# A change to a kernel

A Trainium2 kernel in raw Bass. Each change is traced through the code before it is run; then its result is given, and at the end why.

## The inputs

The reference program's inputs, by name, type and shape:

~~~text
x: float32 [12500, 128]
src: int32 [412500]
dst: int32 [412500]
edge_attr_64: float32 [412500, 64]
L0_gnn_W_in: float32 [128, 128]
L0_gnn_b_in: float32 [128]
L0_gnn_W_out: float32 [128, 128]
L0_gnn_b_out: float32 [128]
L0_gnn_w_ih: float32 [384, 256]
L0_gnn_w_hh: float32 [384, 128]
L0_gnn_b_ih: float32 [384]
L0_gnn_b_hh: float32 [384]
L1_gnn_W1: float32 [320, 128]
L1_gnn_b1: float32 [128]
L1_gnn_W2: float32 [128, 128]
L1_gnn_b2: float32 [128]
L1_gnn_Wa: float32 [64, 1]
L1_gnn_ba: float32 [1]
~~~

## The kernel

This version passes the check below. Parts that the changes do not touch are left out, as marked.

~~~python
import concourse.bass as bass
from concourse import mybir
import numpy as np
F32 = mybir.dt.float32
I32 = mybir.dt.int32
BF16 = mybir.dt.bfloat16
ALU = mybir.AluOpType
ACT = mybir.ActivationFunctionType
AXX = mybir.AxisListType.X
P = 128
N, D, E, BOND = 12500, 128, 412500, 64
NB = -(-N // P)
NPAD = NB * P
LAST = N - (NB - 1) * P
HU, HV = 13, 8
BK = HU * HV
# ... lines 17 to 20 left out
HALF = RING // 2
QUAD = 4
# ... lines 23 to 25 left out
SG = 27
SCOLS = P * SG
assert SCOLS >= SLOTS + RING
HS = SLOTS // 2
SIDE = HS * P
# ... lines 31 to 39 left out
QPS = 5
QSTEPS = HS // HALF
# ... lines 42 to 47 left out
MIX = 16
assert MIX >= HALF + QPS and (QSTEPS + 1) * MIX <= S_COLS
HC, CG = 110, 5
# ... lines 51 to 55 left out
HEAD = 2
# ... lines 57 to 73 left out
TRIO = 3
assert SG % TRIO == 0 and TRIO * P <= 512
GRPS = 4
DEEP = GRPS * HALF
LOOK = 2 * GRPS
# ... lines 79 to 81 left out
class Chain:
    def __init__(self, engine, sem):
        self.engine, self.sem, self.base, self.turn, self.per, self.n = engine, sem, 0, 0, 0, 0
    def loop(self, turn, per):
        self.turn, self.per, self.n = turn, per, 0
    def end(self, turns):
        assert self.n == self.per, (self.n, self.per)
        self.base += turns * self.per
        self.turn, self.per, self.n = 0, 0, 0
# ... lines 91 to 98 left out
    def wait(self, mark=None):
# ... lines 100 to 107 left out
class Core:
    def __init__(self, nc, ins, out):
# ... lines 110 to 118 left out
        self.before = sb("before", [P, P], BF16)
        self.after = sb("after", [P, P], BF16)
        self.ident_b = sb("ident_b", [P, P], BF16)
        self.ones = sb("ones", [P, P], BF16)
        self.ones_f = sb("ones_f", [P, P])
# ... lines 124 to 141 left out
        self.sum_out = self.p3_flat[:, 0:(NB + 1) * (D + 1)].rearrange("p (b d) -> p b d", d=D + 1)
        self.spare = self.p3_flat[:, (NB + 1) * (D + 1):(NB + 1) * XW]
        self.bank = [nc.alloc_psum_tensor(f"bank{n}", [P, 512], F32) for n in range(8)]
# ... lines 145 to 149 left out
        self.edges = [dram("edges_a", [SIDE_ROWS + P, REC]), dram("edges_b", [SIDE_ROWS + P, REC])]
# ... lines 151 to 169 left out
    def sem(self, name):
        self.stage_sems.append(self.nc.alloc_semaphore(name))
        return self.stage_sems[-1]
# ... lines 173 to 180 left out
def load_constants_and_count(c):
# ... lines 182 to 191 left out
    after = scratch[:, 7000:7000 + TT // 2].bitcast(BF16)
# ... lines 193 to 207 left out
    with nc.Block() as block:
# ... lines 209 to 250 left out
        def _(pool):
            pool.memset(raw[:, 1, TT:TT + 1], (1 << 30)).then_inc(s_fill, 1)
            pool.memset(c.ones[:, :], 1.0).then_inc(s_z, 1)
            pool.memset(c.ones_f[:, :], 1.0).then_inc(s_z, 1)
            pool.memset(c.part(spare + REC + D, 8), 0.0).then_inc(s_z, 1)
            pool.memset(c.zeros_b[:, :], 0.0).then_inc(s_z, 1)
            pool.memset(c.acc[:, :, :], 0.0).then_inc(c.s_acc0, 1)
            pool.wait_ge(c.s_acc0, 1)
# ... lines 259 to 299 left out
        def _(pe):
# ... lines 301 to 304 left out
            with pe.Fori(0, HSTEPS // 2) as i:
                for n in range(2):
                    pe.wait_ge(s_dig, 4 * i + 2 * n + 2)
                    for t in range(0, HC, CG):
                        last = nc.tensor.matmul(cross, us[n][:, t:t + CG, :].rearrange("p t d -> p (t d)"),
# ... lines 310 to 315 left out
            for t in range(CG):
                last = nc.tensor.matmul(counts, c.ident[0:CG * HU, t * HU:(t + 1) * HU],
# ... lines 318 to 321 left out
def make_slot_tables(c, jobs, label, scratch):
# ... lines 323 to 331 left out
    with nc.Block() as block:
        @block.sync
        def _(sp):
            for k, (row, slotno, tables, col, limit, shift_by) in enumerate(jobs):
                sg = slotno.shape[1]
                if k:
                    sp.wait_ge(s_made, 4 * k)
                sp.dma_start(cnt, c.cnt_dram[row:row + 1, :].to_broadcast([P, BK])).then_inc(s_in, 16)
                sp.wait_ge(s_made, 4 * k + 4)
                sp.dma_start(c.run_dram[row:row + 1, :], rest[0:1, :]).then_inc(s_out, 16)
                made = (part(576, sg).bitcast(I32), part(640, sg).bitcast(I32), part(512, sg).bitcast(BF16)[:, 0:sg])
                for table, values in zip(tables, made):
                    sp.dma_start(table[:, col:col + P * sg].rearrange("o (p s) -> (o p) s", p=P),
                                 values).then_inc(s_out, 16)
            sp.wait_ge(s_out, 64 * len(jobs))
        @block.vector
        def _(dve):
            step = Chain(dve, s_step)
            step.link(nc.vector.memset(zero, 0.0))
            for k, (row, slotno, tables, col, limit, shift_by) in enumerate(jobs):
# ... lines 352 to 354 left out
                starts, blocks = part(576, sg).bitcast(I32), part(640, sg).bitcast(I32)
# ... lines 356 to 378 left out
S_STARTS, S_BLOCKS, D_STARTS, D_BLOCKS = 0, 32, 64, 96
# ... lines 380 to 400 left out
        def _(sp):
            sp.dma_start(run, c.run_dram[0:1, 0:NB].to_broadcast([TP, NB])).then_inc(s_run, 16)
            sp.wait_ge(s_run, 16)
# ... lines 404 to 427 left out
        def _(pe):
            unsorted = nc.tensor.value_load(c.flag[0:1, 0:1], min_val=0, max_val=E)
            with pe.If(unsorted > 0):
                with pe.Fori(0, TU) as i:
                    for k in range(PT):
                        pe.wait_ge(s_h, i * PT + k + 1)
                        pe.wait_ge(s_pos, i * PT + k)
                        nc.tensor.matmul(ranks, c.before[0:TP, 0:TP], hot, start=True, stop=True)
                        nc.tensor.matmul(totals, c.ones[0:TP, 0:TP], hot, start=True, stop=True).then_inc(s_rank, 1)
# ... lines 437 to 458 left out
def slot_values(c, engine, row, first, n, most=None):
    if most is None:
        most = {S_STARTS: SIDE, D_STARTS: E}.get(row, NB)
    return c.nc.values_load_multi_w_load_instructions(
        c.tab[row:row + 1, bass.ds(first, n)], engines=(engine,), min_val=0, max_val=most,
        skip_runtime_bounds_check_because="make_slot_tables clamps them")[1]
def list_ids_by_slot(c):
# ... lines 466 to 469 left out
    STEPS, W = SG // TRIO, TRIO * P
    area = lambda first, words: c.p3_flat[:, first:first + words]
    starts = area(0, SG).bitcast(I32)
    blocks = area(64, SCOLS // 2).bitcast(BF16)
# ... lines 474 to 490 left out
    with nc.Block() as block:
# ... lines 492 to 508 left out
        def _(pool):
            pool.wait_ge(s_tab, 48)
            for t in range(STEPS):
                if t >= 2:
                    pool.wait_ge(s_cast, t - 1)
                for j in range(TRIO):
                    pool.indirect_dma_start(
                        out=raw[t % 2][:, j * 2 * P:(j + 1) * 2 * P], out_offset=None, in_=runs,
                        in_offset=bass.IndirectOffsetOnAxis(ap=starts[:, t * TRIO + j:t * TRIO + j + 1], axis=0),
                    ).then_inc(s_raw[t % 2], 16)
# ... lines 519 to 558 left out
        def _(pe):
            for t in range(STEPS):
                pe.wait_ge(s_cast, t + 1)
                if t >= 2:
                    pe.wait_ge(s_made, 2 * (t - 1))
                for j in range(TRIO):
                    for k in range(2):
                        last = nc.tensor.transpose(turned[k][t % 2][:, j * P:(j + 1) * P], ids[t % 2][:, j, k, :], c.ident)
                last.then_inc(s_turned, 1)
        @block.scalar
        def _(act):
            for t in range(STEPS):
                act.wait_ge(s_turned, t + 1)
                if t >= 2:
                    act.wait_ge(s_out[t % 2], 16 * (t // 2))
                nc.scalar.copy(lists[t % 2][:, :, DST, :], grouped(turned[1][t % 2])).then_inc(s_dst, 1)
def sum_in_first(c):
    nc = c.nc
    s_tab, s_ready, s_zero, s_go = c.sem("p_tables"), c.sem("p_iota"), c.sem("p_zeroed"), c.sem("p_go")
    s_ids, s_g = c.sems("p_ids_in", LOOK), c.sems("p_gathered", DEEP)
# ... lines 579 to 583 left out
    W = D + 1
    IN_BANKS = ((0, 3), (3, 6), (6, HALF))
    NI, ADDED_0 = len(IN_BANKS), 2 * HALF
    TURNS_P = B_GROUP // LOOK
    gath = c.part(0, DEEP * W).rearrange("p (k r) -> p k r", k=DEEP)
# ... lines 589 to 607 left out
    with nc.Block() as block:
        @block.sync
        def _(sp):
            def load_ids(u, g):
                sp.dma_start(ids[g][:, GATHER:BUCKET + 1, :].rearrange("p f k -> p (f k)"),
                             c.slots_d[:, bass.ds(u, 1), GATHER * HALF:(BUCKET + 1) * HALF]
                             .rearrange("p o w -> p (o w)")).then_inc(s_ids[g], 16)
                sp.dma_start(ids[g][:, BUCKET + 1, :],
                             c.slots_d[:, bass.ds(u + B_GROUP, 1), BUCKET * HALF:(BUCKET + 1) * HALF]
                             .rearrange("p o w -> p (o w)")).then_inc(s_ids[g], 16)
# ... lines 618 to 637 left out
        def _(dve):
            nc.vector.tensor_copy(c.iota_p, c.iota).then_inc(s_ready, 1)
            nc.vector.memset(gath[:, :, D:W], 1.0).then_inc(s_zero, 1)
            nc.vector.memset(c.p3_x[:, NB - 1:NB + 1, :], 0.0).then_inc(s_zero, 1)
            nc.vector.memset(none, 0.0).then_inc(s_zero, 1)
            dve.wait_ge(s_zero, 3)
            dve.wait_ge(s_ready, 1)
            def mark(i, g, ahead=0):
                u = i * LOOK + (LOOK * ahead + g)
                dve.wait_ge(s_ids[g], 32 * i + (32 * ahead + 32))
# ... lines 648 to 655 left out
            def turn(i):
                for g in range(LOOK):
                    u = i * LOOK + g
                    mark(i, (g + 1) % LOOK, ahead=(g + 1) // LOOK)
                    blocks = slot_values(c, mybir.EngineType.DVE, D_BLOCKS, u * HALF, HALF)
                    for r, (a, b) in enumerate(IN_BANKS):
                        dve.wait_ge(s_agg, u * NI + (GRPS * NI + r + 1))
                        for k in range(a, b):
                            to = c.acc[:, bass.ds(blocks[k], 1), :].rearrange("p o d -> p (o d)")
                            dve.wait_ge(s_acc, u * HALF + (k + ADDED_0))
                            nc.vector.tensor_tensor(to, sums[g % 2][r][:, (k - a) * W:(k - a + 1) * W], to,
                                                    ALU.add).then_inc(s_acc, 1)
                    nc.vector.tensor_copy(kept[:, :, bass.ds(u * HALF, HALF)], counted[g % 2]).then_inc(s_kept, 1)
# ... lines 669 to 692 left out
        def _(act):
            act.wait_ge(s_zero, 3)
            act.dma_start(c.p3_x[:, 0:NB - 1, :], c.ins["x"][0:(NB - 1) * P, :].rearrange("(b p) d -> p b d", p=P)).then_inc(s_x, 16)
            act.dma_start(c.p3_x[0:LAST, NB - 1, :], c.ins["x"][(NB - 1) * P:N, :]).then_inc(s_x, 16)
            act.dma_start(c.x_pad[0:N, :], c.ins["x"]).then_inc(c.s_xpad, 16)
            aside = nc.scalar.value_load(c.flag[0:1, 1:2], min_val=0, max_val=E + P)
            for k in range(COPIES):
                rows_k = E // COPIES
                into = c.bond_d[bass.ds(aside + k * rows_k, rows_k), :]
                act.dma_start(into.rearrange("(s a r) b -> a s (r b)", s=STRIPES, r=PACKET),
                              c.ins["bond"][k * rows_k:(k + 1) * rows_k, :].rearrange(
                                  "(s a r) b -> a s (r b)", s=STRIPES, r=PACKET)).then_inc(c.s_copy[k], 16)
            act.wait_ge(s_x, 32)
            act.wait_ge(c.s_xpad, 16)
        @block.gpsimd
        def _(pool):
            pool.wait_ge(s_zero, 3)
            with pool.Fori(0, TURNS_P) as i:
                for g in range(LOOK):
                    u = i * LOOK + g
                    pool.wait_ge(s_ids[g], 32 * i + 32)
                    pool.wait_ge(s_agg, u * NI + NI)
                    pool.sem_inc(s_go, 1)
                    for k in range(HALF):
                        at = g % GRPS * HALF + k
                        pool.indirect_dma_start(
                            out=gath[:, at, 0:D], out_offset=None, in_=c.ins["x"],
                            in_offset=bass.IndirectOffsetOnAxis(ap=ids[g][:, GATHER, k:k + 1].bitcast(I32), axis=0),
                        ).then_inc(s_g[at], 16)
        @block.tensor
        def _(pe):
            pe.sem_inc(s_kept, 2)
            pe.sem_inc(s_agg, GRPS * NI)
            pe.sem_inc(s_acc, ADDED_0)
            pe.wait_ge(s_zero, 3)
# ... lines 728 to 734 left out
            with pe.Fori(0, TURNS_P) as i:
                for g in range(LOOK):
                    u = i * LOOK + g
                    pe.wait_ge(s_hot, u + 1)
                    for r, (a, b) in enumerate(IN_BANKS):
# ... lines 740 to 742 left out
                        for k in range(a, b):
                            at = g % GRPS * HALF + k
                            pe.wait_ge(s_g[at], 32 * i + 16 * (g // GRPS + 1))
                            last = nc.tensor.matmul(sums[g % 2][r][:, (k - a) * W:(k - a + 1) * W], hot[g % 2][:, k, :],
                                                    gath[:, at, :], start=True, stop=True)
                        last.then_inc(s_agg, 1)
# ... lines 749 to 752 left out
            for j in range(-(-TILES // SAME)):
# ... lines 754 to 756 left out
                for t in range(a, b):
                    last = nc.tensor.transpose(c.bank[j % 2][:, (t - a) * BK:(t - a + 1) * BK], tiles[:, t * P:(t + 1) * P],
                                               c.ident[0:BK, 0:BK])
                last.then_inc(s_turned, 1)
def sort_records(c):
# ... lines 762 to 808 left out
    with nc.Block() as block:
        @block.sync
        def _(sp):
            mixed = c.tab[S_BLOCKS:S_BLOCKS + 1, 0:(QSTEPS + 1) * MIX].rearrange("o (u m) -> o u m", m=MIX)
            def load_ids(t, n):
                sp.dma_start(ids[n].rearrange("p g f k -> p g (f k)"),
                             c.slots_d[:, bass.ds(t * GRPS, GRPS), BUCKET * HALF:PLANES * HALF]).then_inc(s_ids[n], 16)
            def load_rows(u, n):
                sp.dma_start(row_w[n][:, :, 0:ROW],
                             c.slot_rows_d[0:1, bass.ds(u * (HALF * ROW) + AHEAD_R * ROW, HALF * ROW)]
                             .rearrange("o (k w) -> o k w", w=ROW).to_broadcast([P, HALF, ROW])).then_inc(s_row[n], 16)
            def load_bonds(u, q):
                starts = slot_values(c, mybir.EngineType.SP, D_STARTS, u * HALF, QUAD)
                for k, start in zip(range(QUAD * q, QUAD * (q + 1)), starts):
                    sp.dma_start(rec[:, k, HEAD:IDS], c.bond_d[bass.ds(start, P), :]).then_inc(s_bond[q], 16)
            load_ids(0, 0)
# ... lines 825 to 834 left out
            sp.dma_start(mixed[:, 0:QSTEPS, 0:HALF],
# ... lines 836 to 838 left out
            for part in range(SPARTS):
                if part:
                    sp.wait_ge(c.s_copy[part + 1], 16)
                with sp.Fori(part * (TURNS_R // SPARTS), (part + 1) * (TURNS_R // SPARTS)) as i:
                    for g in range(LOOK):
                        u = i * LOOK + g
                        sp.wait_ge(s_sc[2 * (g % GRPS)], i * (2 * QUAD * 16) + g // GRPS * (QUAD * 16))
                        load_bonds(u, 2 * (g % GRPS))
                        sp.wait_ge(s_hot, u * 4 + 12)
                        load_rows(u + 2, g % 2)
                        if g % GRPS == 2:
                            sp.wait_ge(s_xv, i * (2 * LONG) + (g // GRPS * 2 * QUADS + XV_0))
                            load_ids(i * 2 + (g // GRPS + 1), (g // GRPS + 1) % 2)
            for n in range(2):
                sp.wait_ge(s_ids[n], 16 * (TURNS_R + (1 if n == 0 else 0)))
                sp.wait_ge(s_row[n], 16 * (GRPS * TURNS_R + 1))
# ... lines 855 to 861 left out
            with nc.allow_non_contiguous_dma(reason="five of sixteen"):
                sp.dma_start(mixed[:, 0:QSTEPS, HALF:HALF + QPS],
                             c.q_tables[1][:, 0:QSTEPS * QPS].rearrange("o (u k) -> o u k", k=QPS)).then_inc(s_tab, 16)
# ... lines 865 to 867 left out
        def _(dve):
# ... lines 869 to 876 left out
            def mark(n, to):
                for k in range(0, HALF, 2):
                    nc.vector.tensor_scalar(hot_t[to][:, k:k + 2, :], locals_[n][:, k:k + 2, :], index, None,
                                            ALU.is_equal).then_inc(s_hot, 1)
            def locate(i, g):
                u, n, t = i * LOOK + g, g % 2, g // GRPS
                dve.wait_ge(s_ids[t], 16 * i + 16)
                if g % GRPS == 0:
# ... lines 885 to 887 left out
                own = [bucket_f[:, g % GRPS * HALF + k:g % GRPS * HALF + k + 1] for k in range(HALF)]
# ... lines 889 to 891 left out
                dve.wait_ge(s_row[n], (16 * GRPS) * i + 16 * (g // 2 + 1))
# ... lines 893 to 911 left out
            with dve.Fori(0, TURNS_R) as i:
                for g in range(LOOK):
                    locate(i, g)
                    dve.wait_ge(s_x, (i * LOOK + g) * 2 + (X_0 - 2))
                    mark(g % 2, (g + 2) % GRPS)
            for n in range(2):
                dve.wait_ge(s_row[n], 16 * (GRPS * TURNS_R + 1))
# ... lines 919 to 925 left out
            for s in range(2):
# ... lines 927 to 936 left out
                starts, blocks, nodes = quads[s]
                nc.vector.tensor_scalar(starts, shift, float(SIDE), None, ALU.min).then_inc(s_made, 1)
                nc.vector.tensor_scalar(blocks, past, float(NB), None, ALU.min).then_inc(s_made, 1)
# ... lines 940 to 942 left out
        def _(pe):
            pe.sem_inc(s_x, X_0)
            pe.sem_inc(s_xv, XV_0)
            pe.wait_ge(s_first, 4)
            def find(i, g, h):
                blocks = slot_values(c, mybir.EngineType.PE, D_BLOCKS, i * (LOOK * HALF) + (HALF * g + QUAD * h), QUAD)
                q = (2 * g + h) % QUADS
                pe.wait_ge(s_xv, i * (2 * LONG) + (2 * (2 * g + h) + 2))
                for j in range(QUAD):
                    x = c.p3_x[:, bass.ds(blocks[j], 1), :].rearrange("p o d -> p (o d)")
                    last = nc.tensor.matmul(found[q][:, j, :], hot_t[g % GRPS][:, QUAD * h + j, :], x, start=True, stop=True,
                                            skip_group_check=True)
                last.then_inc(s_x, 1)
            with pe.Fori(0, TURNS_R) as i:
# ... lines 957 to 961 left out
        def _(act):
            act.wait_ge(s_first, 4)
            def load_bonds(u, q):
                starts = slot_values(c, mybir.EngineType.Activation, D_STARTS, u * HALF + QUAD, QUAD)
                for k, start in zip(range(QUAD * q, QUAD * (q + 1)), starts):
                    act.dma_start(rec[:, k, HEAD:IDS], c.bond_d[bass.ds(start, P), :]).then_inc(s_bond[q], 16)
            def fill(i, g, h):
                q, t = (2 * g + h) % QUADS, g // GRPS
# ... lines 970 to 972 left out
                nc.scalar.copy(both, ids[t][:, g % GRPS, 1:3, QUAD * h:QUAD * (h + 1)]
# ... lines 974 to 980 left out
            for part in range(SPARTS):
                if part:
                    act.wait_ge(c.s_copy[part + 1], 16)
                with act.Fori(part * (TURNS_R // SPARTS), (part + 1) * (TURNS_R // SPARTS)) as i:
                    for g in range(LOOK):
                        if g % GRPS == 0:
                            act.wait_ge(s_ids[g // GRPS], 16 * i + 16)
                        for h in range(2):
                            fill(i, g, h)
                        q = 2 * ((g + 2) % GRPS) + 1
                        act.wait_ge(s_sc[q], i * (2 * QUAD * 16) + (g + 2) // GRPS * (QUAD * 16))
# ... lines 992 to 995 left out
        def _(pool):
            pool.wait_ge(s_first, 4)
            for s in range(2):
                with pool.Fori(s * (TURNS_R // 2), (s + 1) * (TURNS_R // 2)) as i:
                    for n in range(LONG):
                        q = n % QUADS
                        pool.wait_ge(s_pos, i * LONG + (n + 1))
                        pool.wait_ge(s_xv, i * (2 * LONG) + (XV_0 + 2 * n + 2))
                        pool.sem_inc(s_go, 1)
                        for k in range(QUAD * q, QUAD * (q + 1)):
                            pool.indirect_dma_start(
                                out=c.edges[s], out_offset=bass.IndirectOffsetOnAxis(ap=pos[:, k:k + 1], axis=0),
                                in_=rec[:, k, :], in_offset=None).then_inc(s_sc[q], 16)
            for q in range(QUADS):
                pool.wait_ge(s_sc[q], QUAD * 16 * 2 * TURNS_R)
def sum_rest(c):
    nc = c.nc
    s_zero, s_step, s_go = c.sem("s_zeroed"), c.sem("s_steps"), c.sem("s_go")
    TURN_V, s_loc = 4, c.sems("s_locals_in", 4)
    s_ids, s_win, s_g = c.sems("s_ids_in", LOOK), c.sems("s_windows_in", 4), c.sems("s_gathered", DEEP)
# ... lines 1016 to 1025 stand in the diff
    hot_in = c.part(top, 2 * HALF * P).rearrange("p (k b) -> p k b", k=2 * HALF)
    top += 2 * HALF * P
    hot_out = c.part(top, 2 * QPS * QW * P).rearrange("p (k b) -> p k b", k=2 * QPS * QW)
    assert top + 2 * QPS * QW * P <= RINGW
    win = c.spare[:, 0:2 * QPS * QW * WIN].rearrange("p (j k r) -> p j k r", j=2 * QPS, k=QW)
    top = 2 * QPS * QW * WIN
    far = c.spare[:, top:top + (DEEP - NEAR) * W].rearrange("p (k r) -> p k r", k=DEEP - NEAR)
    assert top + (DEEP - NEAR) * W <= (NB + 1) * (XW - D - 1)
    gath = [near[:, k, :] for k in range(NEAR)] + [far[:, k, :] for k in range(DEEP - NEAR)]
    lo_out = c.small[:, 24:24 + QPS * QW]
    ids = [c.small[:, 128 + n * HALF:128 + (n + 1) * HALF] for n in range(LOOK)]
    local = [c.small[:, 256 + n * HALF:256 + (n + 1) * HALF] for n in range(TURN_V)]
    out_bank = [c.bank[0:2], c.bank[2:4]]
    in_bank = c.bank[4:7]
    with nc.Block() as block:
        @block.sync
        def _(sp):
            def load_ids(u, g):
                sp.dma_start(ids[g], c.slots_d[:, bass.ds(u + B_GROUP, 1), GATHER * HALF:(GATHER + 1) * HALF]
                             .rearrange("p o w -> p (o w)")).then_inc(s_ids[g], 16)
            def load_locals(u, n):
                sp.dma_start(local[n], c.slots_d[:, bass.ds(u + B_GROUP, 1), LOCAL * HALF:(LOCAL + 1) * HALF]
                             .rearrange("p o w -> p (o w)")).then_inc(s_loc[n], 16)
            def load_windows(u, g, edges):
                starts = slot_values(c, mybir.EngineType.SP, S_STARTS, u * QPS, QPS)
                for h, (a, b) in enumerate(OUT_BANKS):
                    sp.wait_ge(s_agg_out, u * NO + (h + 1))
                    for j in range(a, b):
                        sp.dma_start(win[:, g * QPS + j, :, :],
                                     edges[bass.ds(starts[j], QUADROWS), IDS:REC].rearrange("(p k) r -> p k r", k=QW)
# ... lines 1056 to 1086 stand in the diff
                nc.vector.tensor_tensor(hot_in[:, a:b, :], local[g].unsqueeze(2).to_broadcast([P, HALF, P]),
                                        c.iota_p.unsqueeze(1).to_broadcast([P, HALF, P]), ALU.is_equal).then_inc(s_hot_in, 1)
            def prepare_out(i, g, h, ahead=0):
                a, b = OUT_BANKS[h]
                first = g % 2 * QPS
                lo = lo_out[:, a * QW:b * QW]
                dve.wait_ge(s_win[2 * (g % 2) + h], i * (8 * TURN_V * (b - a)) + 16 * (b - a) * (TURN_V // 2 * ahead + g // 2 + 1))
                step.link(nc.vector.tensor_tensor(
                    lo.rearrange("p (j k) -> p j k", k=QW), win[:, first + a:first + b, :, 0],
                    c.blk_s[:, bass.ds(i * (TURN_V * QPS) + ((g + TURN_V * ahead) * QPS + a), b - a)]
                    .unsqueeze(2).to_broadcast([P, b - a, QW]), ALU.subtract))
                nc.vector.tensor_tensor(hot_out[:, (first + a) * QW:(first + b) * QW, :],
                                        lo.unsqueeze(2).to_broadcast([P, (b - a) * QW, P]),
                                        c.iota_p.unsqueeze(1).to_broadcast([P, (b - a) * QW, P]),
                                        ALU.is_equal).then_inc(s_hot_out, 1)
            def add_in(u, blocks):
                for r, (a, b) in enumerate(IN_BANKS):
                    dve.wait_ge(s_agg_in, u * NI + (IN_0 + r + 1))
                    for k in range(a, b):
                        to = c.acc[:, bass.ds(blocks[k], 1), :].rearrange("p o d -> p (o d)")
                        dve.wait_ge(s_acc_in, u * HALF + (ADDED_IN_0 + k))
                        nc.vector.tensor_tensor(to, in_bank[r][:, (k - a) * W:(k - a + 1) * W], to,
                                                ALU.add).then_inc(s_acc_in, 1)
            def add_out(u, g, blocks):
# ... lines 1111 to 1140 stand in the diff
                    for r, (a, b) in enumerate(IN_BANKS):
                        pool.wait_ge(s_agg_in, i * (LOOK * NI) + (NI * g + r + 1))
                        pool.sem_inc(s_go, 1)
                        for k in range(a, b):
                            at = g % GRPS * HALF + k
                            pool.indirect_dma_start(
                                out=gath[at][:, 0:D], out_offset=None, in_=c.ins["x"],
                                in_offset=bass.IndirectOffsetOnAxis(ap=ids[g][:, k:k + 1].bitcast(I32), axis=0),
                            ).then_inc(s_g[at], 16)
        @block.tensor
        def _(pe):
            pe.sem_inc(s_agg_in, IN_0)
# ... lines 1153 to 1159 stand in the diff
                    pe.wait_ge(s_acc_out, u * QPS + b)
                    for j in range(a, b):
                        at = g % 2 * QPS + j
                        for k in range(QW):
                            last = nc.tensor.matmul(out_bank[g % 2][h][:, (j - a) * W:(j - a + 1) * W],
                                                    hot_out[:, at * QW + k, :], win[:, at, k, 2:2 + W],
# ... lines 1166 to 1185 stand in the diff
                                                 c.sem("n_tables_made"), c.sem("n_tables_out"))
    s_in, s_step, s_t, s_tc = c.sems("n_in", XSLOTS), c.sem("n_steps"), c.sem("n_transposed"), c.sem("n_copied")
    s_zero, s_col, s_fold, s_folded = c.sem("n_zeroed"), c.sem("n_bias_in"), c.sem("n_folds"), c.sem("n_folds_copied")
    s_bias, s_biases, s_rc, s_mean = c.sem("n_bias_pieces"), c.sems("n_bias_rows", 3), c.sem("n_counts"), c.sem("n_means")
    s_gate, s_sig, s_pre, s_tanh = c.sem("n_gates"), c.sem("n_sig"), c.sem("n_pre"), c.sem("n_tanh")
    s_y, s_var, s_std, s_h, s_ht, s_htc = c.sem("n_y"), c.sem("n_var"), c.sem("n_std"), c.sem("n_h"), c.sem("n_ht"), c.sem("n_htc")
    s_pq, s_high, s_q, s_rem, s_mid, s_low = (c.sem("n_pq"), c.sem("n_p_high"), c.sem("n_q_copied"), c.sem("n_p_rest"),
                                              c.sem("n_p_mid"), c.sem("n_p_low"))
    s_hout, s_qout = c.sems("n_h_out", 2), c.sems("n_q_out", 2)
    W = D + 1
    top = [0]
    def place(words, part=P, dt=F32):
        top[0] += words
        return c.part(top[0] - words, words)[0:part, :].bitcast(dt)
    xs = [place(D) for _ in range(XSLOTS)]
    m_in, m_out = ([place(D) for _ in range(2)] for _ in range(2))
    m_t = [place(3 * P) for _ in range(2)]
    has_t = [place(P // 2, 9, BF16) for _ in range(2)]
    rz = [place(2 * D) for _ in range(2)]
# ... lines 1205 to 1217 left out
    assert top[0] <= RINGW
# ... lines 1219 to 1228 left out
    assert side[0] <= (NB + 1) * (XW - D - 1)
    FOUR = 4
# ... lines 1231 to 1233 left out
    blocks = lambda g: range(FOUR * g, min(FOUR * (g + 1), NB))
    upto = lambda g: min(FOUR * (g + 1), NB)
    size = lambda g: D * len(blocks(g))
    by_block = lambda ap, g: ap[:, 0:size(g)].rearrange("p (b d) -> p b d", d=D)
    those = lambda ap, g: ap[:, blocks(g).start:blocks(g).stop, :]
# ... lines 1239 to 1243 left out
    with nc.Block() as block:
        @block.sync
        def _(sp):
            sp.wait_ge(s_zero, 4)
# ... lines 1248 to 1259 left out
            def reload(i, j):
                b = i * TURN + j
                sp.wait_ge(s_y, b + 1)
                sp.dma_start(xs[j % XSLOTS], c.x_pad[bass.ds((b + XSLOTS) * P, P), :]).then_inc(s_in[j % XSLOTS], 16)
            with sp.Fori(0, TURNS_N - 1) as i:
# ... lines 1265 to 1268 left out
            def store(rows, g, source, out):
                b = blocks(g)
                sp.dma_start(rows[b.start * P:b.stop * P, :].rearrange("(b p) d -> p b d", p=P),
                             by_block(source[g % 2], g)).then_inc(out[g % 2], 16)
            for g in range(G):
# ... lines 1274 to 1282 left out
                if g == G - 3:
# ... lines 1284 to 1286 left out
                    sp.dma_start(c.tab[S_BLOCKS:S_BLOCKS + 1, :], c.s_tables[2]).then_inc(s_tab, 16)
# ... lines 1288 to 1295 left out
        def _(dve):
            step = Chain(dve, s_step)
            nc.vector.memset(col_in, 0.0).then_inc(s_zero, 1)
            nc.vector.memset(col_out, 0.0).then_inc(s_zero, 1)
            nc.vector.memset(third, 0.0).then_inc(s_zero, 1)
            dve.wait_ge(s_zero, 3)
            nc.vector.memset(third[:, 2:3], 1.0).then_inc(s_zero, 1)
            nc.vector.memset(has, 1.0).then_inc(s_zero, 1)
            step.mark(nc.vector.tensor_scalar(rc_in, c.acc[:, :, D], 1.0, None, ALU.max))
            step.mark(nc.vector.tensor_scalar(rc_out, c.sum_out[:, :, D], 1.0, None, ALU.max))
            dve.wait_ge(s_zero, 5)
            for k, sums in enumerate((c.acc, c.sum_out)):
                nc.vector.tensor_scalar(has[:, :, :, k], sums[:, :, D:W].to_broadcast([P, NB + 1, 3]), 1.0, None,
# ... lines 1309 to 1328 left out
            def gru(i, j):
                n, b, x = j % 2, i * TURN + j, xs[j % XSLOTS]
                y = flat(nodes[:, bass.ds(b, 1), :])
# ... lines 1332 to 1339 left out
                dve.sem_inc(s_go, 1)
                step.link(nc.vector.bn_stats(st, y))
                dve.sem_inc(s_go, 1)
                step.link(nc.vector.bn_aggr(st2, st))
                nc.vector.tensor_copy(flat(mv[:, bass.ds(b, 1), :]), st2).then_inc(s_var, 1)
            with dve.Fori(0, TURNS_N - 1) as i:
# ... lines 1346 to 1348 left out
            step.end(TURNS_N - 1)
# ... lines 1350 to 1357 left out
            def normalise(g):
# ... lines 1359 to 1362 left out
                for k, b in enumerate(blocks(g)):
# ... lines 1364 to 1410 left out
        def _(pe):
            pe.wait_ge(c.s_w, 15 * 16)
            pe.wait_ge(s_zero, 4)
# ... lines 1414 to 1435 left out
            pe.sem_inc(s_tc, 4)
            pe.sem_inc(s_pre, 2)
# ... lines 1438 to 1467 left out
            def transpose(g):
# ... lines 1469 to 1471 left out
                for k in range(len(blocks(g))):
                    last = nc.tensor.transpose(turned[g % 2][:, k * P:(k + 1) * P], h1[g % 2][:, k * D:(k + 1) * D], c.ident)
                last.then_inc(s_ht, 1)
            def products(g):
# ... lines 1476 to 1482 left out
                for k in range(len(blocks(g))):
# ... lines 1484 to 1486 left out
                    last = nc.tensor.matmul(to_q[:, cols], hT[g % 2][:, cols], c.weight(W_1B), start=True, stop=True,
                                            skip_group_check=True)
                last.then_inc(s_pq, 1)
# ... lines 1490 to 1495 left out
        def _(act):
            def scale(b, n):
                act.wait_ge(s_t, b + 1)
                for to, sums, rc in ((m_in[n], c.acc, rc_in), (m_out[n], c.sum_out, rc_out)):
                    nc.scalar.activation(to, flat(sums[:, bass.ds(b, 1), 0:D]), ACT.Copy,
                                         scale=rc[:, bass.ds(b, 1)]).then_inc(s_mean, 1)
# ... lines 1502 to 1506 left out
            act.sem_inc(s_t, 2)
            act.sem_inc(s_gate, 2)
# ... lines 1509 to 1545 left out
def messages(c):
    nc, ins = c.nc, c.ins
    OCTS, PAIR, BANKS_M = 4, 2 * BOND, ((0, 3), (3, 6), (6, HALF))
    s_zero, s_wide, s_ld, s_g = c.sem("m_zeroed"), c.sem("m_wide_in"), c.sems("m_loaded", OCTS), c.sems("m_gathered", OCTS)
# ... lines 1550 to 1558 left out
    gath = [beyond[:, g * HALF * D:(g + 1) * HALF * D].rearrange("p (k d) -> p k d", d=D) for g in range(OCTS)]
# ... lines 1560 to 1581 left out
    def load(engine, engine_type, to, row, m, sem):
        starts = slot_values(c, engine_type, row, m * HALF, HALF, most=SIDE_ROWS)
        for k in range(HALF):
            first_w = k % 2 * HEAD
            engine.dma_start(to[:, k // 2, k % 2 * EW:(k % 2 + 1) * EW],
                             c.edges[row // B_STARTS][bass.ds(starts[k], P), first_w:first_w + EW]).then_inc(sem, 16)
    with nc.Block() as block:
        @block.sync
        def _(sp):
            sp.wait_ge(s_zero, 5)
            sp.sem_inc(s_both, 1)
            for n in range(2):
                sp.dma_start(wide[n * BOND:(n + 1) * BOND, n * D:(n + 1) * D], ins["W1c"]).then_inc(s_wide, 16)
                with nc.allow_non_contiguous_dma(reason="one value per partition"):
                    sp.dma_start(wide_a[n * BOND:(n + 1) * BOND, n:n + 1], ins["Wa"]).then_inc(s_wide, 16)
            with sp.Fori(0, A_LAST - B_FIRST) as j:
                for g in range(OCTS):
                    sp.wait_ge(s_both, j * OCTS + (g + 1))
                    load(sp, mybir.EngineType.SP, other, B_STARTS, j * OCTS + (B_FIRST * OCTS + g), s_alt)
            for g in range(OCTS):
                sp.wait_ge(s_ld[g], ALL * (TURNS_M + 1))
            sp.wait_ge(s_alt, ALL * OCTS * (A_LAST - B_FIRST))
        @block.vector
        def _(dve):
            nc.vector.memset(c.acc[:, :, :], 0.0).then_inc(s_zero, 1)
            nc.vector.memset(c.p3_x[:, NB, :], 0.0).then_inc(s_zero, 1)
            nc.vector.memset(wide, 0.0).then_inc(s_zero, 1)
            nc.vector.memset(wide_a, 0.0).then_inc(s_zero, 1)
            nc.vector.tensor_copy(iota_w, c.iota).then_inc(s_zero, 1)
            dve.wait_ge(s_zero, 5)
# ... lines 1612 to 1617 left out
            def find(i, g, ahead=0, shared=None):
                dve.wait_ge(s_ld[g], ALL * i + ALL * (ahead + 1))
# ... lines 1620 to 1627 left out
            def mark_src(i, g, ahead=0):
                dve.wait_ge(s_lo, i * OCTS + (ahead * OCTS + g + 1))
                nc.vector.tensor_tensor(onehot[g], lo[g].unsqueeze(2).to_broadcast([P, HALF, P]),
                                        iota_w.unsqueeze(1).to_broadcast([P, HALF, P]), ALU.is_equal).then_inc(s_hot, 1)
            def add_gathered(i, g, ahead=0):
                for q in range(2):
                    dve.wait_ge(s_x, i * (2 * OCTS) + (X_0 + 2 * (ahead * OCTS + g) + q + 1))
                    dve.wait_ge(s_g[g], ALL * i + ALL * (ahead + 1))
# ... lines 1636 to 1638 left out
            def add_sums(i, g):
                blocks = slot_values(c, mybir.EngineType.DVE, S_BLOCKS, i * (OCTS * HALF) + g * HALF, HALF)
# ... lines 1641 to 1670 left out
        def _(pool):
            def gather(i, g):
# ... lines 1673 to 1675 left out
                pool.sem_inc(s_go, 1)
                for k in range(HALF):
                    if k == QUAD:
                        pool.wait_ge(s_t, i * OCTS + (T_0 + g + 1))
                        pool.sem_inc(s_go, 1)
# ... lines 1681 to 1683 left out
                    ).then_inc(s_g[g], 16)
# ... lines 1685 to 1689 left out
        def _(pe):
            for sem, first in ((s_x, X_0), (s_t, T_0), (s_tc, TC_0), (s_pre, PRE_0), (s_w, W_0), (s_msg, MSG_0),
                               (s_agg, AGG_0), (s_acc, ACC_0)):
                pe.sem_inc(sem, first)
            pe.wait_ge(s_zero, 5)
            pe.wait_ge(s_wide, 64)
            def transposes(i, g, ahead=0):
# ... lines 1697 to 1703 left out
                for k in range(HALF // 2):
                    last = nc.tensor.transpose(b_bank[:, k, :], edge[g][:, k, HEAD:HEAD + 2 * BOND], c.ident)
                last.then_inc(s_t, 1)
            def products(i, g, ahead=0):
                m, n = ahead * OCTS + g, g % 2
                pe.wait_ge(s_tc, i * (2 * OCTS) + (TC_0 + 2 * m + 2))
                for q in range(2):
                    blocks = slot_values(c, mybir.EngineType.PE, S_BLOCKS, i * (OCTS * HALF) + (m * HALF + QUAD * q), QUAD)
                    pe.wait_ge(s_pre, i * (2 * OCTS) + (PRE_0 + 2 * m - 1 + q))
                    for r in range(2):
# ... lines 1714 to 1716 left out
                        for j in range(2 * r, 2 * r + 2):
                            p = c.p3_x[:, bass.ds(blocks[j], 1), :].rearrange("p o d -> p (o d)")
                            last = nc.tensor.matmul(x_bank[q][:, j * D:(j + 1) * D], hot_t[n][:, QUAD * q + j, :], p,
# ... lines 1720 to 1723 left out
                for pair in range(HALF // 2):
                    last = nc.tensor.matmul(w_bank[:, 2 * pair:2 * pair + 2], bond_t[n][:, pair, :], wide_a, start=True,
                                            stop=True, skip_group_check=True)
                last.then_inc(s_wx, 1)
            def sum_up(i, g):
                for r, (a, b) in enumerate(BANKS_M):
                    pe.wait_ge(s_acc, i * (OCTS * HALF) + (ACC_0 - HALF + g * HALF + b))
                    pe.wait_ge(s_msg, i * (OCTS * HALF) + (MSG_0 + g * HALF + b))
                    for k in range(a, b):
                        last = nc.tensor.matmul(sums[r][:, (k - a) * (D + 1):(k - a + 1) * (D + 1)], onehot[g][:, k, :],
# ... lines 1734 to 1744 left out
        def _(act):
# ... lines 1746 to 1754 left out
            def message(i, g):
# ... lines 1756 to 1760 left out
                for q in range(2):
                    act.wait_ge(s_pre, i * (2 * OCTS) + (PRE_0 + 2 * g + q + 1))
                    for k in range(QUAD * q, QUAD * (q + 1)):
                        nc.scalar.activation(msg[n][:, k, 0:D], gath[g][:, k, :], ACT.Relu,
                                             scale=msg[n][:, k, D:D + 1]).then_inc(s_msg, 1)
# ... lines 1766 to 1787 left out
def finish(c):
    nc = c.nc
    FOUR, CHUNK = 4, 5
# ... lines 1791 to 1806 left out
    blocks = lambda g: range(FOUR * g, min(FOUR * (g + 1), NB))
    upto = lambda g: min(FOUR * (g + 1), NB)
    chunk = lambda k: slice(FOUR * CHUNK * k, min(FOUR * CHUNK * (k + 1), NB))
    with nc.Block() as block:
        @block.sync
        def _(sp):
            for k in range(NB // HB):
                sp.dma_start(y[:, k * HB:(k + 1) * HB, :],
                             c.h_dram[k * HB * P:(k + 1) * HB * P, :].rearrange("(b p) d -> p b d", p=P)).then_inc(s_h[k], 16)
            for k in range(CHUNKS):
                b = chunk(k)
                sp.wait_ge(s_o, b.stop)
                whole = min(b.stop, NB - 1)
                sp.dma_start(c.out[b.start * P:whole * P, :].rearrange("(b p) d -> p b d", p=P),
                             y[:, b.start:whole, :]).then_inc(s_out, 16)
            sp.dma_start(c.out[(NB - 1) * P:N, :], y[0:LAST, NB - 1, :]).then_inc(s_out, 16)
            sp.wait_ge(s_out, 16 * (CHUNKS + 1))
        @block.tensor
        def _(pe):
            def transposes(g):
                if g >= 2:
                    pe.wait_ge(s_tc, g - 1)
                for j, b in enumerate(blocks(g)):
                    last = nc.tensor.transpose(turned[g % 2][:, j * P:(j + 1) * P], c.acc[:, b, 0:D], c.ident)
# ... lines 1831 to 1833 left out
            for g in range(GROUPS_F):
# ... lines 1835 to 1837 left out
                for j, b in enumerate(blocks(g)):
                    last = nc.tensor.matmul(product[g % 4][:, j * D:(j + 1) * D], sums_t[g % 2][:, j * P:(j + 1) * P],
# ... lines 1840 to 1957 left out
~~~

## The check

Each version is built for the chip and then run in the instruction-level simulator with its race detector on. The run must end, and the outputs must be finite and agree with the reference within bounds. A version can fail by a data race, a semaphore race, a deadlock, NaN or inf, wrong values, a read of memory that it has not written, or a refusal by the build. The simulator fills memory that was never written with NaN and refuses most reads of bytes that still belong to an earlier tile. The race detector takes semaphore waits and drains, with what follows from them, as order. Queue order serves between TensorE's matmuls and transposes, except in the row-tile case below; on another engine it does not order a compute instruction's write after an earlier compute instruction's read, whatever the distance. It also counts as data races, when nothing orders them, two engines on one PSUM bank and 32-partition quadrant, reads included; two matmuls from different row tiles of one tiling mode into one bank and quadrant; and two Pool instructions in which different Q7 cores both read or both write the same 16 partitions, the cores being counted from each operand's start partition. A wait on an engine's compute instruction covers its earlier compute instructions. Most reads of SBUF or PSUM bytes last written under another tensor's name are refused, padding included.

## Change 1, to the kernel above

~~~diff
--- before.py
+++ after.py
@@ -1016,10 +1016,14 @@
     s_hot_in, s_hot_out = c.sem("s_hot_in"), c.sem("s_hot_out")
     s_agg_in, s_agg_out, s_acc_in, s_acc_out = (c.sem("s_in_summed"), c.sem("s_out_summed"), c.sem("s_in_added"),
                                                 c.sem("s_out_added"))
-    W, AHEAD = D + 1, 5
+    s_blank = c.sem("s_blanked")
+    W, AHEAD, LEAD = D + 1, 5, 4
     IN_BANKS, OUT_BANKS = ((0, 3), (3, 6), (6, HALF)), ((0, 3), (3, QPS))
     NI, NO = len(IN_BANKS), len(OUT_BANKS)
-    IN_0, OUT_0, ADDED_IN_0, ADDED_OUT_0 = GRPS * NI, 2 * NO, HALF, 2 * QPS
+    OUT_0, ADDED_IN_0, ADDED_OUT_0, HOT_0 = 2 * NO, HALF, 2 * QPS, 3
+    IN_0 = GRPS * NI
+    TURNS_S = QSTEPS // TURN_V
+    assert LEAD == TURN_V and TURNS_S * TURN_V == QSTEPS
     NEAR = 26
     near = c.part(0, NEAR * W).rearrange("p (k r) -> p k r", k=NEAR)
     top = NEAR * W
@@ -1056,31 +1060,27 @@
                                      ).then_inc(s_win[2 * g + h], 16)
             for g in range(AHEAD):
                 load_ids(g, g)
-            for n in range(TURN_V):
-                load_locals(n, n)
             for n, edges in enumerate(c.edges):
                 with sp.Fori(n * (QSTEPS // 2 // LOOK), (n + 1) * (QSTEPS // 2 // LOOK)) as i:
                     for g in range(LOOK):
-                        u = i * LOOK + g
-                        load_windows(u, g % 2, edges)
-                        sp.wait_ge(s_agg_in, u * NI + (IN_0 - (LOOK - AHEAD - 1) * NI))
-                        load_ids(u + AHEAD, (g + AHEAD) % LOOK)
-                        sp.wait_ge(s_hot_in, u + 1)
-                        load_locals(u + TURN_V, g % TURN_V)
-            for k in range(2):
-                load_windows(QSTEPS + k, k, c.edges[1])
+                        v, last = i * LOOK + g, (g - 3) % GRPS * HALF + HALF - 1
+                        load_windows(v, g % 2, edges)
+                        sp.wait_ge(s_hot_in, v)
+                        load_locals(v, g % TURN_V)
+                        sp.wait_ge(s_g[last], i * (16 * LOOK // GRPS) + 16 * ((g - 3) // GRPS + 1))
+                        load_ids(v + AHEAD, (g + AHEAD) % LOOK)
             for g in range(LOOK):
                 sp.wait_ge(s_ids[g], 16 * (QSTEPS // LOOK + (1 if g < AHEAD else 0)))
             for n in range(TURN_V):
-                sp.wait_ge(s_loc[n], 16 * (QSTEPS // TURN_V + 1))
+                sp.wait_ge(s_loc[n], 16 * (QSTEPS // TURN_V))
         @block.vector
         def _(dve):
             step = Chain(dve, s_step)
+            dve.sem_inc(s_hot_in, HOT_0)
             nc.vector.memset(near[:, :, D:W], 1.0).then_inc(s_zero, 1)
             nc.vector.memset(far[:, :, D:W], 1.0).then_inc(s_zero, 1)
-            nc.vector.memset(c.sum_out, 0.0).then_inc(s_zero, 1)
             nc.vector.tensor_copy(c.iota_p, c.iota).then_inc(s_zero, 1)
-            dve.wait_ge(s_zero, 4)
+            dve.wait_ge(s_zero, 3)
             def prepare_in(i, g, ahead=0):
                 a, b = g % 2 * HALF, (g % 2 + 1) * HALF
                 dve.wait_ge(s_loc[g], 16 * i + (16 * ahead + 16))
@@ -1111,30 +1111,51 @@
                 for h, (a, b) in enumerate(OUT_BANKS):
                     dve.wait_ge(s_agg_out, u * NO + (OUT_0 + h + 1))
                     for j in range(a, b):
-                        to = c.sum_out[:, bass.ds(blocks[HALF + j], 1), :].rearrange("p o d -> p (o d)")
+                        to = c.sum_out[:, bass.ds(blocks[j], 1), :].rearrange("p o d -> p (o d)")
                         dve.wait_ge(s_acc_out, u * QPS + (ADDED_OUT_0 + j))
                         nc.vector.tensor_tensor(to, out_bank[g % 2][h][:, (j - a) * W:(j - a + 1) * W], to,
                                                 ALU.add).then_inc(s_acc_out, 1)
+            def blocks_in(u):
+                return slot_values(c, mybir.EngineType.DVE, S_BLOCKS, u * MIX, HALF)
+            def blocks_out(v):
+                return slot_values(c, mybir.EngineType.DVE, S_BLOCKS, v * MIX + HALF, QPS)
+            def turn(i, g, most=QSTEPS):
+                u = i * TURN_V + g
+                add_in(u, blocks_in(u))
+                if g + LEAD < most:
+                    add_out(u + LEAD, g, blocks_out(u + LEAD))
+                for h in range(NO):
+                    if g + LEAD + 2 < most:
+                        prepare_out(i, (g + LEAD + 2) % TURN_V, h, (g + LEAD + 2) // TURN_V)
+                if g + 2 < most:
+                    prepare_in(i, (g + 2) % TURN_V, (g + 2) // TURN_V)
             for g in range(2):
                 for h in range(NO):
                     prepare_out(0, g, h)
+            for g in range(2):
                 prepare_in(0, g)
-            with dve.Fori(0, QSTEPS // TURN_V) as i:
+            dve.wait_ge(s_blank, 1)
+            for v in range(LEAD):
+                add_out(v, v, blocks_out(v))
+                for h in range(NO):
+                    prepare_out(0, (v + 2) % TURN_V, h, (v + 2) // TURN_V)
+            with dve.Fori(0, TURNS_S - 2) as i:
                 step.loop(i, TURN_V * NO)
                 for g in range(TURN_V):
-                    u, g2, ahead = i * TURN_V + g, (g + 2) % TURN_V, (g + 2) // TURN_V
-                    blocks = slot_values(c, mybir.EngineType.DVE, S_BLOCKS, u * MIX, HALF + QPS)
-                    add_in(u, blocks)
-                    add_out(u, g, blocks)
-                    for h in range(NO):
-                        prepare_out(i, g2, h, ahead)
-                    prepare_in(i, g2, ahead)
-            step.end(QSTEPS // TURN_V)
+                    turn(i, g)
+            step.end(TURNS_S - 2)
+            for i in range(TURNS_S - 2, TURNS_S):
+                for g in range(TURN_V):
+                    turn(i, g, QSTEPS - i * TURN_V)
             dve.wait_ge(s_acc_in, HS + ADDED_IN_0)
             dve.wait_ge(s_acc_out, QSTEPS * QPS + ADDED_OUT_0)
+        @block.scalar
+        def _(act):
+            nc.scalar.activation(c.sum_out.rearrange("p b d -> p (b d)"),
+                                 c.ones_f[:, 0:1].to_broadcast([P, (NB + 1) * W]), ACT.Copy, scale=0.0).then_inc(s_blank, 1)
+            act.wait_ge(s_blank, 1)
         @block.gpsimd
         def _(pool):
-            pool.wait_ge(s_zero, 4)
             with pool.Fori(0, QSTEPS // LOOK) as i:
                 for g in range(LOOK):
                     pool.wait_ge(s_ids[g], 16 * i + 16)
@@ -1153,7 +1174,7 @@
             pe.sem_inc(s_agg_out, OUT_0)
             pe.sem_inc(s_acc_in, ADDED_IN_0)
             pe.sem_inc(s_acc_out, ADDED_OUT_0)
-            pe.wait_ge(s_zero, 4)
+            pe.wait_ge(s_zero, 3)
             def sum_out(u, g):
                 for h, (a, b) in enumerate(OUT_BANKS):
                     pe.wait_ge(s_hot_out, u * NO + (h + 1))
@@ -1166,20 +1187,26 @@
                                                     start=(k == 0), stop=(k == QW - 1))
                     last.then_inc(s_agg_out, 1)
             def sum_in(i, g):
-                u = i * LOOK + g
-                pe.wait_ge(s_hot_in, u + 1)
+                u = i * TURN_V + g
+                pe.wait_ge(s_hot_in, u + (HOT_0 + 1))
                 for r, (a, b) in enumerate(IN_BANKS):
                     pe.wait_ge(s_acc_in, u * HALF + b)
                     for k in range(a, b):
-                        pe.wait_ge(s_g[g % GRPS * HALF + k], 16 * (LOOK // GRPS) * i + 16 * (g // GRPS + 1))
+                        pe.wait_ge(s_g[g * HALF + k], 16 * i + 16)
                         last = nc.tensor.matmul(in_bank[r][:, (k - a) * W:(k - a + 1) * W], hot_in[:, g % 2 * HALF + k, :],
-                                                gath[g % GRPS * HALF + k], start=True, stop=True)
+                                                gath[g * HALF + k], start=True, stop=True)
                     last.then_inc(s_agg_in, 1)
-            sum_out(0, 0)
-            with pe.Fori(0, QSTEPS // LOOK) as i:
-                for g in range(LOOK):
+            for v in range(LEAD + 1):
+                sum_out(v, v)
+            with pe.Fori(0, TURNS_S - 2) as i:
+                for g in range(TURN_V):
                     sum_in(i, g)
-                    sum_out(i * LOOK + (g + 1), (g + 1) % LOOK)
+                    sum_out(i * TURN_V + (g + LEAD + 1), g + LEAD + 1)
+            for i in range(TURNS_S - 2, TURNS_S):
+                for g in range(TURN_V):
+                    sum_in(i, g)
+                    if i * TURN_V + g + LEAD + 1 < QSTEPS:
+                        sum_out(i * TURN_V + (g + LEAD + 1), g + LEAD + 1)
 def node_update(c):
     nc, ins = c.nc, c.ins
     s_go, s_tab, s_cnt, s_list, s_made, s_put = (c.sem("go3"), c.sem("n_tables"), c.sem("n_counts_in"), c.sem("n_list_steps"),
~~~

### Trace

1. Hunks in order.
- Constants: adds `s_blank`, `LEAD`=4, `HOT_0`=3, `TURNS_S`. `IN_0` keeps its value.
- SP: the four early `load_locals` and two trailing `load_windows` go. Locals load in the loop behind `s_hot_in`, and `load_ids` waits on `s_g[last]` instead of `s_agg_in`. The end count for `s_loc` drops by one load.
- DVE start: `s_hot_in` is raised by 3, the `sum_out` memset goes, and `s_zero` counts 3.
- DVE body: out-sums run four steps ahead of in-sums, the last two turns are unrolled, and the block reads are split.
- ScalarE: writes zeros to `c.sum_out`, signalled on `s_blank`.
- Pool: loses its `s_zero` wait.
- PE: `s_zero` becomes 3, five `sum_out` calls come first, and the loop turns over 4 steps.

2. New ScalarE write. It reads `c.ones_f[:, 0:1]` broadcast with scale 0.0. `pool.memset(c.ones_f[:, :], 1.0)` wrote those bytes in the first stage under that name, so 1.0*0.0 is a finite 0. The output has 99*129 = 12771 fp32 per partition, within ScalarE's 64K SBUF limit in the Trainium skill's page "ScalarE: Activation LUTs". The first reader and writer of `sum_out` is `add_out(0)`, behind `dve.wait_ge(s_blank, 1)`. `far` lies in `c.spare`, which starts at (NB+1)*(D+1), just past the zeroed range.

3. Removed Pool wait. Could a gather meet the memset of ones? Gathers write `gath[at][:, 0:D]`; the memsets write `near[:, :, D:W]` and `far[:, :, D:W]`. The bytes are disjoint. PE reads both parts after `s_zero` 3 (near, far, iota: three increments) and after `s_g`. That closes.

4. Locals. SP at v waits `s_hot_in >= v`. With 3 added at the start, this means v-3 calls of `prepare_in`, the last being v-4, the previous user of `local[v % 4]`. At v=0..3 the wait is met by the 3 alone; at v=4 it needs `prepare_in(0)`. DVE waits `16*i + 16*ahead + 16`: for u=6 (i=1, g=2, or i=0, ahead=1) that is 32, the second load. At the end each of four semaphores has QSTEPS/4 loads, matching the final wait. PE waits `u + 4`, which is u+1 real increments. The `sem_inc` precedes all others on DVE.

5. Windows. `load_windows(v)` waits `s_agg_out >= 2v+h+1`; less 4, that is bank h of `sum_out(v-2)`. At v=2 it is 5, i.e. `sum_out(0)` bank 0. PE in turn had waited for the `prepare_out` that read the window. For `prepare_out(u+6)` with g=0, i=0: g'=2, ahead=1, parity 0, wait 16*(b-a)*(2+1+1) = four loads: v=0, 2, 4, 6. Correct. The column index is (2+4)*5+a. Correct too.

6. Counts.
- `prepare_out`: 4 + 2 calls of steps before the loop cover 0..5; the loop adds 4(T-2); the unrolled part adds g=0,1. Total 4T.
- `add_out`: 4 + 4(T-2) + 4 = 4T.
- `prepare_in`: 2 + 4(T-2) + 4 + 2 = 4T.
- `sum_out`: 5 + 4(T-2) + 3 = 4T.
- `sum_in`: 4T.
- Removing the trailing window loads leaves no wait asking for step QSTEPS or later, because `g + LEAD + 2 < most` stops it.
- Chain: each loop turn links 4*2 = 8, equal to `TURN_V * NO`. The bodies of `link` and `loop` are left out; the earlier code also linked before the loop. Links after `end` use `base += turns * self.per`.

7. Does anything wait in a circle? Start: SP loads windows 0, locals 0, windows 1, locals 1. DVE prepares out 0 and 1 and in 0 and 1. PE runs `sum_out(0)` and `(1)`; their acc waits at most 10 are met by `ADDED_OUT_0`. DVE `add_out(0)` releases `sum_out(2)` (10+3 against 10 + 3 adds). SP v=3 needs gather 0, which has ids 0 and `s_agg_in` 12. SP v=6 issues windows 6 after `sum_out(4)`, then waits `s_hot_in` 6 = `prepare_in(2)`. DVE turn 0 does `add_in(0)`, `add_out(4)`, `prepare_out(6)`, `prepare_in(2)`; windows 6 is already issued before SP's wait, so it advances. In general, turn u needs windows u+6. SP reaches them after `prepare_in(u+1)` (turn u-1), gather u+2 (needs `sum_in(u-2)`), and `sum_out(u+4)`, which PE runs after `sum_in(u-1)`. PE's `sum_out(u+5)` needs `add_out(u+3)`, from turn u-1. No cycle.

8. PSUM. `sum_out` calls with g+5 use banks of parity (g+5)%2, equal to the step's parity since 4i is even; `add_out(u+4, g)` has matching parity. A bank is rewritten only after `s_acc_out >= u*5+b`, the adds of step u-2 in that bank. In-banks wait `u*8+b` less 8, the adds of u-1 (taking `HALF` as 8; its definition is left out). Different engines therefore do not share a bank at once.

9. DVE reuse. Is `lo_out` overwritten while its reader is still live? Calls always alternate h=0, h=1. Between a read of h=0's part and its next write stands h=1's linked instruction, whose wait covers earlier DVE work; the symmetric case holds for h=1. `hot_out` for u+6 follows `add_out(u+4)`, which waits for the matmuls. `hot_in` for u+2 follows `add_in(u)`. Successive adds retain their `s_acc_in` and `s_acc_out` waits.

10. The ids. `load_ids(v+5)` overwrites the index tile of gather v-3. The values: g=3, i=0 is `s_g[7] >= 16`; g=7 is `s_g[7] >= 32`, gather 4; i=1, g=0 is `s_g[15] >= 32`, gather 5. For v=0..2 the value is 0 and ids 5..7 are fresh. Right numbers, but the wait names only the last column's DMA. Are columns 0..6 covered? Their data transfers are separate DMAs. The overwritten bytes, however, are offsets, which the Pool cores read when building descriptors. Pool issues those instructions in order, and the last one's completion follows its own generation, which likely orders the reads. If the detector held an offset read open until that DMA's own completion, this might be a race. The Trainium skill says Q7 cores compute SWDGE descriptors before data moves, which favours the first reading. The gathered rows themselves are guarded by PE's own waits on every `s_g[g * HALF + k]`.

11. Gather slots: PE waits `16*i + 16` on slot g, load i+1 of that slot. Pool's reuse waits on bank r of step u-4, whose columns a..b are the ones refilled. Agreement holds through the last unrolled turn.

12. Block reads: `v*MIX + HALF` with `QPS` values addresses the out columns, and `blocks[j]` starts there; the in part keeps `u*MIX`. Both match the `mixed` layout written earlier.

13. Weighing. Counts, parities, the queue order across engines and the new zeroing all close. The riskiest new access is the overwrite of `ids` behind `sp.wait_ge(s_g[last], ...)`. That line likely closes it; some doubt stays there, as a possible data race. The forecast is a pass.

Verdict before the run: it passes the check (chance of passing: 77 in 100).

### Result

The version passed the check. It also gave the right result on a Trainium2 chip.

## Why change 1 passed

A near version failed with a semaphore race:

~~~text
SemaphoreRace: SP (I-23611) waits for semaphore $159 s_hot_in >= 1, which can be met by PE (I-13045) (incremented it to 2) and also by DVE (I-10609) (incremented it to 3), DVE (I-10619) (incremented it to 4): on hardware the wait may pass after either.
~~~

From that version to this one:

~~~diff
--- before.py
+++ after.py
@@ -1021,5 +1021,5 @@
     IN_BANKS, OUT_BANKS = ((0, 3), (3, 6), (6, HALF)), ((0, 3), (3, QPS))
     NI, NO = len(IN_BANKS), len(OUT_BANKS)
-    OUT_0, ADDED_IN_0, ADDED_OUT_0, HOT_0 = 2 * NO, HALF, 2 * QPS, 2
+    OUT_0, ADDED_IN_0, ADDED_OUT_0, HOT_0 = 2 * NO, HALF, 2 * QPS, 3
     IN_0 = GRPS * NI
     TURNS_S = QSTEPS // TURN_V
@@ -1059,5 +1059,4 @@
                                      edges[bass.ds(starts[j], QUADROWS), IDS:REC].rearrange("(p k) r -> p k r", k=QW)
                                      ).then_inc(s_win[2 * g + h], 16)
-            load_locals(0, 0)
             for g in range(AHEAD):
                 load_ids(g, g)
@@ -1068,5 +1067,5 @@
                         load_windows(v, g % 2, edges)
                         sp.wait_ge(s_hot_in, v)
-                        load_locals(v + 1, (g + 1) % TURN_V)
+                        load_locals(v, g % TURN_V)
                         sp.wait_ge(s_g[last], i * (16 * LOOK // GRPS) + 16 * ((g - 3) // GRPS + 1))
                         load_ids(v + AHEAD, (g + AHEAD) % LOOK)
@@ -1074,8 +1073,9 @@
                 sp.wait_ge(s_ids[g], 16 * (QSTEPS // LOOK + (1 if g < AHEAD else 0)))
             for n in range(TURN_V):
-                sp.wait_ge(s_loc[n], 16 * (QSTEPS // TURN_V + (1 if n == 0 else 0)))
+                sp.wait_ge(s_loc[n], 16 * (QSTEPS // TURN_V))
         @block.vector
         def _(dve):
             step = Chain(dve, s_step)
+            dve.sem_inc(s_hot_in, HOT_0)
             nc.vector.memset(near[:, :, D:W], 1.0).then_inc(s_zero, 1)
             nc.vector.memset(far[:, :, D:W], 1.0).then_inc(s_zero, 1)
@@ -1131,7 +1131,8 @@
                     prepare_in(i, (g + 2) % TURN_V, (g + 2) // TURN_V)
             for g in range(2):
-                prepare_in(0, g)
                 for h in range(NO):
                     prepare_out(0, g, h)
+            for g in range(2):
+                prepare_in(0, g)
             dve.wait_ge(s_blank, 1)
             for v in range(LEAD):
@@ -1174,5 +1175,4 @@
             pe.sem_inc(s_acc_in, ADDED_IN_0)
             pe.sem_inc(s_acc_out, ADDED_OUT_0)
-            pe.sem_inc(s_hot_in, HOT_0)
             pe.wait_ge(s_zero, 3)
             def sum_out(u, g):
~~~

`s_hot_in` could most easily have broken. It needs a head start so that SP's `sp.wait_ge(s_hot_in, v)` passes before any real mark. `dve.sem_inc(s_hot_in, HOT_0)` gives it as the first DVE instruction of the block, and every later increment printed for it comes from `prepare_in`, also on DVE. Waits for 1 to 3 are therefore met by that one `sem_inc`, and the wait for 4 by `prepare_in(0)`.

In the near version `pe.sem_inc(s_hot_in, HOT_0)`, with 2, stood on PE while DVE made the marks. Nothing ordered the two engines. The message shows PE bringing the semaphore to 2 and DVE to 3 and 4, with SP's wait `>= 1` able to pass after either. The rule comes from the message: an increment that a wait does not count, but that could meet it in place of one that it counts, must be ordered after that wait or after the increments that it counts.

The value 3 belongs to the moved load. `load_locals(v, g % TURN_V)` overwrites the tile of step v-4, so v-3 marks must be in, and v = 3 + (v-3). The near version loaded v+1, needed v-2 marks, and so used 2. Its count was right and its owner wrong. Harm from it on a chip: not run.

The trace in hindsight. The forecast was right. Step 4 decided it: "The sem_inc precedes all others on DVE". It never asked whether another engine also raises `s_hot_in`, the one question that separates the near version.

Step 4 has one false detail: for u=6 it allows "or i=0, ahead=1". That case marks only steps 4 and 5. Step 6 comes from i=1, g=2, ahead=0, and 16 + 16 = 32 stands.

Step 6 also says that the body of `loop` is left out. It is printed: it sets `turn` and `per` and puts `n` to 0. Step 8 says that the definition of `HALF` is left out, but `HALF = RING // 2` is printed; only `RING` is missing.

Steps 6 and 9 lean on the left-out `Chain.link`, steps 8 and 10 on `HALF` being 8, and step 10 also on a guess about when index reads end. The result shows no race there for the checker, but not when index reads end. The right output on the chip is consistent with it but proves no order.

To carry over. When a change primes a semaphore with a head start, list every engine that increments it: where a real increment could meet a wait in place of the priming, have the priming ordered before the real increments, most simply by putting it first on the engine that makes them, and recount its value against the tile being overwritten.
